# A change to a kernel

A Trainium2 kernel in Tile for eight cores. Each change is traced through the code before it is run; then its result is given, and at the end why.

## The inputs

From the reference program:

~~~python
kernel_name = 'mk_xattn_seq_d1_seqx_r2_4d67ff'
~~~

The reference program's inputs, by name, type and shape, before any split over the cores:

~~~text
x: bfloat16 [8, 224, 512]
ctx_1024: bfloat16 [8, 750, 512]
L0_xattn_Wq: bfloat16 [512, 512]
L0_xattn_bq: bfloat16 [512]
L0_xattn_Wk: bfloat16 [512, 512]
L0_xattn_bk: bfloat16 [512]
L0_xattn_Wv: bfloat16 [512, 512]
L0_xattn_bv: bfloat16 [512]
L0_xattn_Wo: bfloat16 [512, 512]
L0_xattn_bo: bfloat16 [512]
L0_xattn_gamma: bfloat16 [512]
L0_xattn_beta: bfloat16 [512]
~~~

## The kernel

This version passes the check below.

~~~python
import numpy as np
from concourse import mybir
import concourse.bass as bass
from concourse.replica_groups import get_dma_mask_from_physical, logical_to_physical_core_id
from concourse.libnrt import PhysicalAddress
BF = mybir.dt.bfloat16
F32 = mybir.dt.float32
ACT = mybir.ActivationFunctionType
ALU = mybir.AluOpType
B8 = ("core_a", "core_b", "hbm")
def input_shard_spec():
    return {"x": (B8, None, None), "ctx_1024": (B8, None, None)}
def kernel(tc, ins, outs):
    nc = tc.nc
    x, ctx = ins["x"], ins["ctx_1024"]
    out = outs[0]
    Wq, Wk, Wv, Wo = (ins["L0_xattn_W" + n] for n in "qkvo")
    bq, bk, bv, bo = (ins["L0_xattn_b" + n] for n in "qkvo")
    gamma, beta = ins["L0_xattn_gamma"], ins["L0_xattn_beta"]
    H, D, NK, KT = 16, 32, 750, 6
    QO, QN = (0, 126), (126, 98)
    OVER = KT * 128 - NK
    PIECES = tuple(
        (ch, rows, slice(256 * f, 256 * f + 256))
        for ch, n in enumerate(QN)
        for f in range(2)
        for rows in (slice(0, n // 2), slice(n // 2, n))
    )
    ZMAX = 1e18
    MK = 4
    SLOT = 2304
    SCALE = 1.0 / float(np.sqrt(np.float32(D)))
    with (
        tc.tile_pool(name="sb", bufs=1) as sb,
        tc.tile_pool(name="work", bufs=2) as wk,
        tc.tile_pool(name="psS", bufs=3, space=bass.MemoryType.PSUM) as psS,
        tc.tile_pool(name="psP", bufs=2, space=bass.MemoryType.PSUM) as psP,
    ):
        c2 = ctx[:, :, :].rearrange("b s d -> (b s) d")
        x2 = x[:, :, :].rearrange("b s d -> (b s) d")
        cT = sb.tile([128, 4, KT * 128], BF, name="cT")
        xT = sb.tile([128, 4, 224], BF, name="xT")
        WT = {n: sb.tile([128, 4, 512], BF, name="WT" + n) for n in "qkvo"}
        xin = sb.tile([128, 2, 512], BF, name="xin")
        w0 = {n: sb.tile([128, 512], BF, name="w0" + n) for n in "qk"}
        brow = sb.tile([8, 128], BF, name="brow")
        for i, bb in enumerate((bq, bk)):
            nc.gpsimd.dma_start(out=brow[4 * i : 4 * i + 4, :], in_=bb[:].rearrange("(t p) -> t p", p=128))
        nc.sync.dma_start(out=w0["k"][:], in_=Wk[0:128, :])
        nc.scalar.dma_start(out=xin[0 : QN[0], 0, :], in_=x2[0 : QN[0], :])
        nc.scalar.dma_start(out=w0["q"][:], in_=Wq[0:128, :])
        nc.scalar.dma_start(out=xin[0 : QN[1], 1, :], in_=x2[QO[1] : 224, :])
        for i, lo in enumerate((0, 256, NK - 256)):
            nc.sync.dma_start_transpose(out=cT[:, :, 256 * i : 256 * i + 256], in_=c2[lo : lo + 256, :])
        nc.sync.dma_start_transpose(out=WT["k"][:, :, 128:512], in_=Wk[128:512, :])
        nc.sync.dma_start_transpose(out=WT["q"][:, :, 128:512], in_=Wq[128:512, :])
        nc.sync.dma_start_transpose(out=WT["v"][:], in_=Wv[:, :])
        bvb = sb.tile([128, 512], BF, name="bvb")
        gab = sb.tile([128, 512], BF, name="gab")
        beb = sb.tile([128, 512], BF, name="beb")
        nc.sync.dma_start(out=bvb[:], in_=bv[:].partition_broadcast(128))
        nc.sync.dma_start_transpose(out=WT["o"][:], in_=Wo[:, :])
        nc.sync.dma_start(out=gab[:], in_=gamma[:].partition_broadcast(128))
        nc.sync.dma_start(out=beb[:], in_=beta[:].partition_broadcast(128))
        nc.scalar.preload_act_table_set("natural_log_exp_and_others")
        warm = sb.tile([128, 512], BF, name="warm")
        nc.vector.memset(warm[:], 0.0)
        ident = sb.tile([128, 128], BF, name="ident")
        nc.gpsimd.memset(ident[:], 0.0)
        nc.gpsimd.affine_select(
            out=ident[:], in_=ident[:], compare_op=ALU.not_equal, fill=1.0, base=0,
            pattern=[[-1, 128]], channel_multiplier=1,
        )
        idb = [sb.tile([n + 1, n], BF, name=f"idb{n}") for n in QN]
        for t, n in zip(idb, QN):
            nc.gpsimd.affine_select(
                out=t[:], in_=ident[0 : n + 1, 0:n], compare_op=ALU.not_equal, fill=1.0, base=-n,
                pattern=[[0, n]], channel_multiplier=1,
            )
        for a in range(2):
            nc.gpsimd.dma_start(out=xin[QN[a] : QN[a] + 1, a, :], in_=bo[:].unsqueeze(0))
        ones = sb.tile([128, 2, 32], BF, name="ones")
        nc.vector.memset(ones[:], 1.0)
        nc.vector.memset(ones[0:OVER, 1, :], 0.0)
        keep = sb.tile([128, 1], F32, name="keep")
        nc.vector.memset(keep[:], 1.0)
        nc.vector.memset(keep[0:OVER, :], 0.0)
        bvk = sb.tile([128, 512], BF, name="bvk")
        every = [sb.tile([n, 8, 512], BF, name=f"every{c}") for c, n in enumerate(QN)]
        redone = [sb.tile([n, 8, 512], BF, name=f"redone{c}") for c, n in enumerate(QN)]
        Va = sb.tile([128, KT, 512], BF, name="Va")
        P = sb.tile([128, 4 * KT, 4, 224], BF, name="P")
        KTt = sb.tile([128, 4, KT * 128], BF, name="KTt")
        AGAIN = slice(MK * 128, MK * 128 + OVER)
        nc.gpsimd.memset(KTt[:, :, AGAIN], 0.0)
        QT = sb.tile([128, 4, 224], BF, name="QT")
        bias = sb.tile([128, 8], F32, name="bias")
        epst = sb.tile([128, 1], F32, name="epst")
        nc.vector.memset(epst[:], 1e-5)
        L = sb.tile([128, 4, 224], F32, name="L")
        cs = sb.tile([128, 6], F32, name="cs")
        okc = sb.tile([128, 6], BF, name="okc")
        fl = sb.tile([16, 1], mybir.dt.int32, name="fl")
        flags = sb.tile([16, 8, 1], mybir.dt.int32, name="flags")
        anyf = sb.tile([1, 8], mybir.dt.int32, name="anyf")
        OT = sb.tile([128, 4, 224], BF, name="OT")
        wps = psS.tile([128, 2, 512], F32, name="S")
        def warm_up(k):
            for _ in range(k):
                nc.tensor.matmul(wps[:, 0, :], warm[:, 0:128], warm[:], start=True, stop=True)
        def t_x(a):
            n = QN[a]
            ps = psS.tile([128, 4, 512], BF, name="S")[:, :, 0:128]
            for c in range(4):
                nc.tensor.transpose(ps[:, c, 0:n], xin[0:n, a, c * 128 : (c + 1) * 128], ident[0:n, 0:n])
            (nc.vector.tensor_copy if a else nc.scalar.copy)(xT[:, :, QO[a] : QO[a] + n], ps[:, :, 0:n])
        def t_w0(n):
            ps = psS.tile([128, 4, 512], BF, name="S")[:, :, 0:128]
            for c in range(4):
                nc.tensor.transpose(ps[:, c, :], w0[n][:, c * 128 : (c + 1) * 128], ident[:])
            (nc.vector.tensor_copy if n == "k" else nc.scalar.copy)(WT[n][:, :, 0:128], ps[:])
        def t_bias():
            ps = psP.tile([128, 16], BF, name="mm")
            nc.tensor.transpose(ps[:, 0:8], brow[:], ident[0:8, 0:8])
            nc.vector.tensor_copy(bias[:], ps[:, 0:8])
        def q_proj(m):
            ps = psP.tile([128, 224], F32, name="mm")
            for c in range(4):
                nc.tensor.matmul(
                    ps[:], WT["q"][:, c, m * 128 : (m + 1) * 128], xT[:, c, :], start=(c == 0), stop=(c == 3)
                )
                yield 224
            if m == 0:
                nc.scalar.activation(QT[:, m, :], ps[:], ACT.Identity, bias=bias[:, m : m + 1])
            else:
                nc.vector.tensor_scalar(QT[:, m, :], ps[:], bias[:, m : m + 1], None, ALU.add)
        def k_proj(m, lo, n):
            parts = [(max(lo, a), min(lo + n, b)) for a, b in ((0, AGAIN.start), (AGAIN.stop, KT * 128))]
            parts = [slice(a, b) for a, b in parts if a < b]
            ps = psP.tile([128, n], F32, name="mm")
            for p in parts:
                to = ps[:, p.start - lo : p.stop - lo]
                for c in range(4):
                    nc.tensor.matmul(
                        to, WT["k"][:, c, m * 128 : (m + 1) * 128], cT[:, c, p], start=(c == 0), stop=(c == 3)
                    )
                    yield p.stop - p.start
            for p in parts:
                to = ps[:, p.start - lo : p.stop - lo]
                nc.vector.tensor_scalar(KTt[:, m, p], to, bias[:, 4 + m : 5 + m], None, ALU.add)
        def v_proj(kt):
            ps = psP.tile([128, 512], F32, name="mm")
            for c in range(4):
                nc.tensor.matmul(
                    ps[:], cT[:, c, kt * 128 : (kt + 1) * 128], WT["v"][:, c, :], start=(c == 0), stop=(c == 3)
                )
                yield 512
            if kt == MK:
                nc.vector.scalar_tensor_tensor(Va[:, kt, :], ps[:], keep[:], bvk[:], ALU.mult, ALU.add)
            else:
                nc.vector.tensor_tensor(Va[:, kt, :], ps[:], bvb[:], ALU.add)
        def s_unit(lo, hi, o=0, n=224):
            k = hi - lo
            ps = [psS.tile([128, 2, 512], F32, name="S") for _ in range(2)]
            for i in range(lo, hi):
                m, kt = divmod(i, KT)
                for j in range(4):
                    r = slice(32 * j, 32 * j + 32)
                    nc.tensor.matmul(
                        ps[j // 2][:, j % 2, (i - lo) * n : (i - lo + 1) * n],
                        KTt[r, m, kt * 128 : (kt + 1) * 128],
                        QT[r, m, o : o + n],
                        start=True,
                        stop=True,
                    )
            for h in range(2):
                yield
                nc.scalar.activation(
                    P[:, lo:hi, 2 * h : 2 * h + 2, o : o + n].rearrange("p i j q -> p j i q"),
                    ps[h][:, :, 0 : k * n].rearrange("p j (i q) -> p j i q", q=n),
                    ACT.Exp,
                    scale=SCALE,
                )
        def pv(ms, ch, pool=psP):
            n, o, k = QN[ch], QO[ch], len(ms)
            qs = slice(o, o + n)
            if pool is psP:
                acc = psP.tile([128, k, 2, n], F32, name="mm")
            else:
                acc = psS.tile([128, 2, 512], F32, name="S")[:, 0:k, 0 : 2 * n].rearrange("p m (z q) -> p m z q", z=2)
            passes = [
                (m, z, kt)
                for m in ms
                for z, kts in ((0, range(KT - 2)), (1, [*z_terms(m, ch), MK]))
                for kt in kts
            ]
            passes += [(m, 0, kt) for m in ms for kt in range(KT - 2, KT)]
            for i, (m, z, kt) in enumerate(passes):
                for j in range(4):
                    h = 4 * m + j
                    nc.tensor.matmul(
                        acc[32 * j : 32 * j + 32, m - ms[0], z, :],
                        ones[:, int(kt is MK), :] if z else Va[:, kt, 32 * h : 32 * h + 32],
                        (P[:, m * KT + kt] if isinstance(kt, int) else kt)[:, j, qs],
                        start=(i == 0),
                        stop=(kt is MK or (z == 0 and kt == KT - 1)),
                        skip_group_check=True,
                    )
                yield n
            mm = slice(ms[0], ms[0] + k)
            R = wk.tile([128, k, 128], F32, name=f"R{k}")
            nc.scalar.activation(L[:, mm, qs], acc[:, :, 1, :], ACT.Ln)
            yield 0
            nc.scalar.activation(
                R[:, 0:k, 0:n], L[:, mm, qs], ACT.Exp, scale=-1.0,
                accum_out=cs[:, 2 + ms[-1] : 3 + ms[-1]] if ch and ms[-1] != 2 else None,
            )
            yield 0
            nc.vector.tensor_tensor(OT[:, mm, qs], acc[:, :, 0, :], R[:, 0:k, 0:n], ALU.mult)
        Zs, Zb = [[sb.tile([128, 4, 224], BF, name=f"z{n}{m}") for m in range(4)] for n in "sb"]
        def z_terms(m, ch):
            if ch == 0 or m < 2:
                return [Zs[m]]
            return [Zs[2], Zb[2]] if m == 2 else [Zb[3], Zs[3], 5]
        def add(eng, z, m, a, b, qs, js=slice(0, 4)):
            p = [P[:, m * KT + t, js, qs] if isinstance(t, int) else t[:, js, qs] for t in (a, b)]
            eng.tensor_tensor(z[:, js, qs], p[0], p[1], ALU.add)
        def z_sum(U):
            V, G = nc.vector, nc.gpsimd
            if U < 8:
                for m in range(2):
                    k = U - 3 * m
                    if k == 2:
                        add(V, Zs[m], m, 0, 1, slice(0, 224))
                        add(G, Zb[m], m, 2, 3, slice(0, 224))
                    elif k == 3:
                        add(G, Zb[m], m, Zb[m], 5, slice(0, 224))
                    elif k == 4:
                        add(V, Zs[m], m, Zs[m], Zb[m], slice(0, 224))
            for ch in range(2):
                k, qs = U - 6 - 3 * ch, slice(QO[ch], QO[ch] + QN[ch])
                if k == 1:
                    add(V, Zs[2], 2, 0, 1, qs)
                    add(G, Zb[2], 2, 2, 3, qs)
                elif k == 2:
                    add(G, Zb[3], 3, 0, 1, qs)
                    add(G, Zb[2], 2, Zb[2], 5, qs)
                elif k == 3 and ch == 0:
                    add(V, Zs[2], 2, Zs[2], Zb[2], qs)
                    add(V, Zs[3], 3, 2, 3, qs)
                    add(G, Zb[3], 3, Zb[3], 5, qs)
                elif k == 4 and ch == 0:
                    add(V, Zs[3], 3, Zs[3], Zb[3], qs)
        zs = {}
        ys = [sb.tile([n, 512], BF, name=f"y{c}") for c, n in enumerate(QN)]
        def out_proj(ch, ms, fs=(0, 1), first=False, last=False):
            n, o = QN[ch], QO[ch]
            for f in fs:
                c = slice(256 * f, 256 * f + 256)
                if first:
                    zs[ch, f] = psP.tile([128, 256], F32, name="mm")[0:n]
                    nc.tensor.matmul(zs[ch, f], idb[ch][:], xin[0 : n + 1, ch, c], start=True, stop=False)
                    yield 256
                for m in ms:
                    nc.tensor.matmul(
                        zs[ch, f], OT[:, m, o : o + n], WT["o"][:, m, c], start=False, stop=(last and m == ms[-1])
                    )
                    yield 256
        def check_sum(col, ch, sign, ms=slice(0, 4)):
            z = L[:, ms, QO[ch] : QO[ch] + QN[ch]]
            junk = wk.tile([128, 4, 128], BF, name="junk")
            nc.scalar.activation(
                junk[:, 0 : z.shape[1], 0 : QN[ch]], z, ACT.Exp, scale=sign, accum_out=cs[:, col : col + 1]
            )
        def flag():
            nc.vector.tensor_scalar(okc[:], cs[:], ZMAX, None, ALU.is_le)
            count = psS.tile([128, 2, 512], F32, name="S")[0:16, 0, 0:1]
            for i in range(6):
                nc.tensor.matmul(count, ones[:, 0, 0:16], okc[:, i : i + 1], start=(i == 0), stop=(i == 5))
            yield
            nc.vector.tensor_scalar(fl[:], count, 128.0 * 6, None, ALU.is_lt)
        class Norm:
            def __init__(self, ch):
                self.ch, self.n = ch, QN[ch]
                shapes = {"st": [128, 2, 6], "mv": [128, 2], "rs": [128, 1], "t": [128, 512]}
                self.st, self.mv, self.rs, self.t = [wk.tile(v, F32, name=k)[0 : self.n] for k, v in shapes.items()]
            def stats(self):
                for f in range(2):
                    nc.vector.bn_stats(self.st[:, f], zs[self.ch, f])
                nc.vector.bn_aggr(self.mv, self.st)
            def center(self, f):
                c = slice(256 * f, 256 * f + 256)
                nc.vector.scalar_tensor_tensor(
                    self.t[:, c], zs[self.ch, f], self.mv[:, 0:1], gab[0 : self.n, c], ALU.subtract, ALU.mult
                )
            def ln(self):
                nc.scalar.activation(self.rs, self.mv[:, 1:2], ACT.Ln, bias=epst[0 : self.n])
            def exp(self):
                nc.scalar.activation(self.rs, self.rs, ACT.Exp, scale=-0.5)
            def y(self, f):
                c = slice(256 * f, 256 * f + 256)
                nc.vector.scalar_tensor_tensor(
                    ys[self.ch][:, c], self.t[:, c], self.rs, beb[0 : self.n, c], ALU.mult, ALU.add
                )
        E = mybir.EngineType
        def run(g):
            for _ in g:
                pass
        def chain(*gs):
            for g in gs:
                yield from g
        def fill(g, budget):
            while budget > 0:
                c = next(g, None)
                if c is None:
                    return
                budget -= c
        with tc.manual_schedule(engines={E.PE, E.Activation, E.DVE, E.Pool}):
            warm_up(6)
            t_w0("k")
            t_x(0)
            t_bias()
            warm_up(1)
            t_w0("q")
            t_x(1)
            run(k_proj(0, 0, 256))
            run(q_proj(0))
            run(k_proj(0, 256, 256))
            order = [k_proj(0, 512, 256), k_proj(1, 0, 384), k_proj(1, 384, 384), q_proj(1)]
            order += [k_proj(2, 0, 384), q_proj(2), k_proj(2, 384, 384), k_proj(3, 0, 384), q_proj(3)]
            order += [k_proj(3, 384, 384)] + [v_proj(kt) for kt in range(KT)]
            g = chain(*order)
            units = [(2 * i, 2 * i + 2, 0, 224) for i in range(6)]
            units += [(lo, lo + 4, QO[c], QN[c]) for c in range(2) for lo in (12, 16, 20)]
            for U, unit in enumerate(units):
                if U == len(units) - 1:
                    break
                run(s_unit(*unit))
                fill(g, {0: 2488, 1: 2360, 2: 2432, 3: 2232, 4: 1664}.get(U, SLOT))
                z_sum(U)
                if U == 3:
                    nc.gpsimd.tensor_copy(bvk[:], bvb[:])
                    nc.gpsimd.memset(bvk[0:OVER, :], 0.0)
                if U == 8:
                    nc.gpsimd.memset(flags[:], 0)
                    for e in every:
                        nc.gpsimd.memset(e[:, 0, 0:2], 0.0)
            run(g)
            n0, n1 = QN
            z_sum(U)
            run(pv((0, 1), 0))
            g2, g3 = pv((2,), 0), pv((3,), 0, psS)
            fill(g2, 8 * n0)
            fill(g3, 8 * n0)
            run(g2)
            run(g3)
            run(s_unit(*unit))
            add(nc.gpsimd, Zs[3], 3, 2, 3, slice(QO[1], 224))
            check_sum(0, 0, 1.0)
            for f in range(2):
                run(out_proj(0, [0, 1], (f,), first=True))
            for f in range(2):
                run(out_proj(0, [2, 3], (f,), last=True))
            g, g2, g3 = pv((0, 1), 1, psS), pv((2,), 1, psS), pv((3,), 1, psS)
            fill(g, 16 * n1)
            fill(g2, 9 * n1)
            fill(g3, 10 * n1)
            norm = Norm(0)
            norm.stats()
            norm.center(0)
            norm.center(1)
            norm.ln()
            next(g)
            norm.exp()
            next(g)
            norm.y(0)
            run(g)
            next(g2), next(g3), next(g2), next(g3)
            run(g2)
            run(g3)
            norm.y(1)
            run(out_proj(1, [], first=True))
            run(out_proj(1, [0, 1], (0,)))
            run(out_proj(1, [0], (1,)))
            run(out_proj(1, [2, 3], (0,), last=True))
            run(out_proj(1, [1, 2, 3], (1,), last=True))
            check_sum(2, 1, 1.0)
            check_sum(1, 0, -1.0)
            check_sum(4, 1, -1.0, slice(2, 3))
            norm, verdict = Norm(1), flag()
            norm.stats()
            next(verdict)
            norm.ln()
            norm.exp()
            norm.center(0)
            run(verdict)
            norm.y(0)
            norm.center(1)
            norm.y(1)
        def softmax_with_max():
            nc.vector.tensor_copy(KTt[:, :, AGAIN], KTt[:, :, AGAIN.start - OVER : AGAIN.start])
            for ch in range(2):
                n, o = QN[ch], QO[ch]
                for m in range(4):
                    acc = psP.tile([128, 128], F32, name="mm")
                    for j in range(4):
                        h = 4 * m + j
                        r = slice(32 * j, 32 * j + 32)
                        s = psS.tile([128, 2, 512], F32, name="S")
                        for hf in range(2):
                            nc.tensor.matmul(
                                s[0:n, hf, 0:384], QT[r, m, o : o + n], KTt[r, m, 384 * hf : 384 * hf + 384],
                                start=True, stop=True,
                            )
                        p = wk.tile([128, KT, 128], BF, name="slowp")
                        pt = wk.tile([128, KT, 128], BF, name="slowpt")
                        mx = wk.tile([128, 2], F32, name="slowm")
                        nc.vector.reduce_max(mx[0:n, 0:1], s[0:n, :, 0:384], axis=mybir.AxisListType.XY)
                        nc.vector.tensor_scalar(mx[0:n, 0:1], mx[0:n, 0:1], -SCALE, None, ALU.mult)
                        pf = p[0:n].rearrange("q t k -> q (t k)")
                        nc.scalar.activation(
                            pf.rearrange("q (f k) -> q f k", f=2), s[0:n, :, 0:384], ACT.Exp, bias=mx[0:n, 0:1], scale=SCALE
                        )
                        nc.vector.memset(p[0:n, MK, 0:OVER], 0.0)
                        nc.vector.reduce_sum(mx[0:n, 1:2], pf, axis=mybir.AxisListType.X)
                        nc.vector.reciprocal(mx[0:n, 1:2], mx[0:n, 1:2])
                        nc.vector.tensor_scalar(pf, pf, mx[0:n, 1:2], None, ALU.mult)
                        tp = psS.tile([128, KT, 128], BF, name="S")
                        for kt in range(KT):
                            nc.tensor.transpose(tp[:, kt, 0:n], p[0:n, kt, :], ident[0:n, 0:n])
                        nc.vector.tensor_copy(pt[:, :, 0:n], tp[:, :, 0:n])
                        for kt in range(KT):
                            nc.tensor.matmul(
                                acc[r, 0:n], Va[:, kt, 32 * h : 32 * h + 32], pt[:, kt, 0:n],
                                start=(kt == 0), stop=(kt == KT - 1),
                            )
                    nc.vector.tensor_copy(OT[:, m, o : o + n], acc[:, 0:n])
                run(out_proj(ch, [0, 1, 2, 3], first=True, last=True))
                norm = Norm(ch)
                norm.stats()
                norm.ln()
                norm.exp()
                for f in range(2):
                    norm.center(f)
                    norm.y(f)
        groups = [list(range(8))]
        NP = len(PIECES)
        with (
            tc.collective(
                replica_groups=groups, shared_outs=[e[:] for e in every + redone] + [flags[:]], sems=NP + 8
            ) as cc,
            tc.manual_schedule(engines={E.SP}),
        ):
            FLAGS, REDONE = cc.sems[NP], [None, *cc.sems[NP + 1 :]]
            def arms(engines):
                for arm in tc.SwitchCoreId(engines, n=128):
                    base = arm.logical - arm.logical % 8
                    yield arm.logical % 8, [logical_to_physical_core_id(base + r) for r in range(8)]
            def mask(rank, phys):
                return get_dma_mask_from_physical(phys[rank], phys[0])
            def send(dst, src, sem, rank, phys):
                to = PhysicalAddress.from_phys(phys[0])
                cc.remote_dma(
                    dst, src, remote_sem=sem, pid=to.pnc, routing_id=to.rid, dma_engine_mask=mask(rank, phys)
                )
            def send_piece(i, rank, phys):
                ch, rows, cols = PIECES[i]
                send(every[ch][rows, rank, cols], ys[ch][rows, cols], cc.sems[i], rank, phys)
            def own_rows(eng, ch, c=slice(0, 512)):
                eng.dma_start(out=out[0, QO[ch] : QO[ch] + QN[ch], c], in_=ys[ch][:, c])
            def receive(sem, into, phys):
                cc.wait_inc(sem, sum(mask(r, phys).bit_count() for r in range(1, 8)), acquire=[into])
            def receive_piece(i, phys):
                ch, rows, cols = PIECES[i]
                receive(cc.sems[i], every[ch][rows, :, cols], phys)
                to = slice(QO[ch] + rows.start, QO[ch] + rows.stop)
                nc.sync.dma_start(out=out[1:8, to, cols].rearrange("r p f -> p r f"), in_=every[ch][rows, 1:8, cols])
            def load(v, engines):
                return nc.values_load(v, engines=engines, min_val=0, max_val=7)
            for rank, phys in arms([E.Pool, E.SP]):
                if rank == 0:
                    cc.wait_entry_barrier(synchronizes=[e[:] for e in every + redone] + [flags[:]])
                    for i in range(NP):
                        if i == NP // 2:
                            own_rows(nc.sync, 1)
                            receive(FLAGS, flags[:], phys)
                        elif i in (0, 2):
                            own_rows(nc.sync, 0, PIECES[i][2])
                        receive_piece(i, phys)
                    for k in (4, 2, 1):
                        src = flags[0:1, :, 0] if k == 4 else anyf
                        nc.gpsimd.tensor_tensor(anyf[:, 0:k], src[:, 0:k], src[:, k : 2 * k], ALU.add)
                    with tc.If(load(anyf[0:1, 0:1], (E.Pool,)) != 0):
                        slow = [load(flags[0:1, r, 0:1], (E.Pool,)) for r in range(8)]
                        for r in range(1, 8):
                            with tc.If(slow[r] != 0):
                                cc.wait_inc(
                                    REDONE[r], 2 * mask(r, phys).bit_count(), acquire=[e[:, r] for e in redone]
                                )
                                for ch in range(2):
                                    nc.gpsimd.dma_start(
                                        out=out[r, QO[ch] : QO[ch] + QN[ch], :], in_=redone[ch][:, r, :]
                                    )
                else:
                    for i in range(NP):
                        if i == NP // 2:
                            send(flags[:, rank], fl[:], FLAGS, rank, phys)
                        send_piece(i, rank, phys)
            with tc.If(load(fl[0:1, 0:1], (E.PE, E.Activation, E.DVE, E.Pool)) != 0):
                softmax_with_max()
                for rank, phys in arms([E.Pool]):
                    for ch in range(2):
                        if rank == 0:
                            own_rows(nc.gpsimd, ch)
                        else:
                            send(redone[ch][:, rank], ys[ch][:], REDONE[rank], rank, phys)
~~~

## The check

Each version is built for the chip and then run in the instruction-level simulator with its race detector on. The run must end, and the outputs must be finite and agree with the reference within bounds. A version can fail by a data race, a semaphore race, a deadlock, NaN or inf, wrong values, a read of memory that it has not written, or a refusal by the build. The simulator fills memory that was never written with NaN and refuses most reads of bytes that still belong to an earlier tile. Tile gives a tile its slot at its first write; tiles of one tag take their slots in the order in which the code first writes them, while other ready work may be reordered; a deadlock over slots is found when the kernel is built. The race detector takes semaphore waits and drains, with what follows from them, as order. Queue order serves between TensorE's matmuls and transposes, except in the row-tile case below; on another engine it does not order a compute instruction's write after an earlier compute instruction's read, whatever the distance. It also counts as data races, when nothing orders them, two engines on one PSUM bank and 32-partition quadrant, reads included; two matmuls from different row tiles of one tiling mode into one bank and quadrant; and two Pool instructions in which different Q7 cores both read or both write the same 16 partitions, the cores being counted from each operand's start partition. A wait on an engine's compute instruction covers its earlier compute instructions. Most reads of SBUF or PSUM bytes last written under another tensor's name are refused, padding included.

## Change 1, to the kernel above

~~~diff
--- before.py
+++ after.py
@@ -181,13 +181,13 @@
                     ACT.Exp,
                     scale=SCALE,
                 )
-        def pv(ms, ch, pool=psP):
+        def pv(ms, ch, into=None):
             n, o, k = QN[ch], QO[ch], len(ms)
             qs = slice(o, o + n)
-            if pool is psP:
+            if into is None:
                 acc = psP.tile([128, k, 2, n], F32, name="mm")
             else:
-                acc = psS.tile([128, 2, 512], F32, name="S")[:, 0:k, 0 : 2 * n].rearrange("p m (z q) -> p m z q", z=2)
+                acc = into[:, 0:k, 0 : 2 * n].rearrange("p m (z q) -> p m z q", z=2)
             passes = [
                 (m, z, kt)
                 for m in ms
@@ -202,7 +202,7 @@
                         acc[32 * j : 32 * j + 32, m - ms[0], z, :],
                         ones[:, int(kt is MK), :] if z else Va[:, kt, 32 * h : 32 * h + 32],
                         (P[:, m * KT + kt] if isinstance(kt, int) else kt)[:, j, qs],
-                        start=(i == 0),
+                        start=(i == 0 or (into is not None and z == 0 and kt == 0)),
                         stop=(kt is MK or (z == 0 and kt == KT - 1)),
                         skip_group_check=True,
                     )
@@ -221,7 +221,7 @@
         def z_terms(m, ch):
             if ch == 0 or m < 2:
                 return [Zs[m]]
-            return [Zs[2], Zb[2]] if m == 2 else [Zb[3], Zs[3], 5]
+            return [Zs[2], Zb[2]] if m == 2 else [2, 3, 5, Zb[3]]
         def add(eng, z, m, a, b, qs, js=slice(0, 4)):
             p = [P[:, m * KT + t, js, qs] if isinstance(t, int) else t[:, js, qs] for t in (a, b)]
             eng.tensor_tensor(z[:, js, qs], p[0], p[1], ALU.add)
@@ -349,22 +349,24 @@
             n0, n1 = QN
             z_sum(U)
             run(pv((0, 1), 0))
-            g2, g3 = pv((2,), 0), pv((3,), 0, psS)
+            banks = psS.tile([128, 2, 512], F32, name="S")
+            g2, g3 = pv((2,), 0, banks[:, 0:1]), pv((3,), 0, banks[:, 1:2])
             fill(g2, 8 * n0)
             fill(g3, 8 * n0)
             run(g2)
             run(g3)
             run(s_unit(*unit))
-            add(nc.gpsimd, Zs[3], 3, 2, 3, slice(QO[1], 224))
             check_sum(0, 0, 1.0)
             for f in range(2):
                 run(out_proj(0, [0, 1], (f,), first=True))
             for f in range(2):
                 run(out_proj(0, [2, 3], (f,), last=True))
-            g, g2, g3 = pv((0, 1), 1, psS), pv((2,), 1, psS), pv((3,), 1, psS)
+            g, g2, g3 = (
+                pv(ms, 1, psS.tile([128, 2, 512], F32, name="S")) for ms in ((0, 1), (2,), (3,))
+            )
             fill(g, 16 * n1)
             fill(g2, 9 * n1)
-            fill(g3, 10 * n1)
+            fill(g3, 11 * n1)
             norm = Norm(0)
             norm.stats()
             norm.center(0)
~~~

### Trace

1. The hunks in order.
 - `pv` takes `into=None` in place of `pool`. With `into`, `acc` is a view of a tile that the caller makes.
 - `start` becomes true also at `z == 0 and kt == 0` when `into` is given.
 - `z_terms(3, 1)` goes from `[Zb[3], Zs[3], 5]` to `[2, 3, 5, Zb[3]]`.
 - In the tail, `g2` and `g3` of chunk 0 share one `S` tile, `banks`, one bank each; `g2` leaves tag `mm`.
 - The Pool `add` into `Zs[3]` for chunk 1 goes.
 - The three chunk 1 accumulators get `S` tiles in a generator expression.
 - The budget of `g3` becomes `11 * n1`.

2. Hunk 1, the views. `banks` is [128, 2, 512] fp32, 4 KiB per partition, two banks. `banks[:, 1:2]` followed by `into[:, 0:k, 0 : 2 * n]` with k=1, n=126 gives columns 0..251 of bank 1, split into z and q. For `(0, 1)` on chunk 1, k=2 and n=98, so m=0 lies in bank 0 and m=1 in bank 1, columns 0..195. Every index `m - ms[0]` is 0 or 1 and within k. Each matmul output stays inside one bank. The shapes match `L[:, mm, qs]` and `R[:, 0:k, 0:n]`.

3. Start flags, chunk 0. For `(2,)` the passes are z=0 with kt 0..3, z=1 with `Zs[2]` and MK, then z=0 with kt 4, 5. Start falls on the first pass, once for each j, on quadrant j. The Trainium skill's PSUM page says that a first matmul clears the bits of its whole bank over the quadrants it writes, and no others. The first z=1 matmul then finds clear bits and overwrites; later ones add. Would the start of `g3` clear partial sums of `g2`? They are in different banks, so no.

4. Start flags, chunk 1, `(0, 1)`. The order is m=0: z=0 kt 0..3, `Zs[0]`, MK; then m=1 likewise; then kt 4, 5 of both. Starts fall at (0,0,0) and (1,0,0), the latter being the first pass into bank 1. No second start falls in a bank already in use.
 Before the change, bank 1 got no start. A score unit of four 98-column blocks with `start=True` each leaves bits set only on columns 294..391, so columns 0..195 were clear; that explains how the earlier version held. The new flag makes that independent of the slot's history.

5. Does the new `kt == 0` test misfire on a tile or on a z=1 entry? `z == 0` comes before it, and z=0 passes hold only integers. In the z=1 list for m=3 the integers 2, 3, 5 meet `isinstance(kt, int)` and select `P[:, 18 + kt]`. `kt is MK` is true only for 4, so 2, 3 and 5 use `ones[:, 0]` and only MK uses the masked ones. `stop` for z=1 still falls on MK.

6. Hunk 3, the denominator. m=3 on chunk 1 needs kt 0..5 once each, kt 4 masked. The loop breaks at U=11 and `z_sum(U)` then runs with U=11, so k for ch=1 is 11 - 6 - 3 = 2, giving `add(G, Zb[3], 3, 0, 1, qs)`. Those P blocks are i=18, 19, in unit 10 (16..19), written before. Is `Zb[3]` of chunk 1 also given block 5? That add stands under `k == 3 and ch == 0`, which covers chunk 0 columns only. The sum is therefore {0,1} + 2 + 3 + 5 + 4: complete, nothing twice.

7. First writes behind the new reads. P blocks 20, 21, 23 of chunk 1 come from the last `s_unit(*unit)` (lo=20, hi=24), whose two ACT exponentials write j 0..1 and j 2..3. They are emitted before the matmuls of `g3`, and the dependency is tracked on tile P, so TensorE gets a wait. P is not rewritten afterwards.
 The removed Pool add took with it only writes of `Zs[3]` columns 126..223. Their sole reader was the old `z_terms(3, 1)`. Chunk 0 still reads columns 0..125, made at U=9 and U=10.

8. Budgets. Chunk 1 m=3 has 4 + 5 + 2 = 11 passes, and `11 * n1` stops `fill` right after the eleventh yield. m=2 has 4 + 3 + 2 = 9, and `(0, 1)` has 12 + 4 = 16. The next `next(g3)` thus emits the Ln, the following one the Exp, and `run(g3)` the multiply. Chunk 0 has 4 + 2 + 2 = 8 each, matching `8 * n0`.

9. Slots of tag `S` (three). `banks` is first written in `fill(g2, ...)`. It takes one slot; the last `s_unit` takes two, freed by the exponentials of unit 10, which precede on ACT. Then `g`, `g2`, `g3` take three. They need the two score tiles after their exponentials, and `banks` after its last multiply, all emitted earlier on ACT and DVE.
 Does making three tiles at once alter the order? A slot is given at first write, and the fills write `g`, `g2`, `g3` in call order. `flag` takes the next one after those multiplies. No wait points forward, so no cycle appears.

10. Slots of tag `mm` (two). With `g2` gone, the sequence is `pv((0, 1), 0)`, `zs[0,0]`, `zs[0,1]`, `zs[1,0]`, `zs[1,1]`. The first `zs` needs a projection slot freed earlier, the second needs the multiply of `pv((0, 1), 0)`. The later pair waits for `norm.center(0)` and `center(1)`, both emitted before. Each `zs` opens with `start=True`, so which slot it lands in does not matter.

11. Bank conflicts in `banks`. All matmuls of both banks are issued before either Ln. In bank 0, ACT reads z=1, then the Exp makes R, and DVE reads bank 0 only after R; the wait on the Exp covers the earlier Ln. Could the Ln of `g3` on ACT meet the multiply of `g2` on DVE? They are on banks 1 and 0. On chunk 1, `(0, 1)` reads both its banks with a single Ln, and DVE follows through R in the same way.
 The matmuls use all 128 rows and differ in column tile only, so row-tile pairs do not arise within `pv`. Score matmuls from row tiles j=0..3 still go to four separate banks, and `banks` is a different slot.

12. Legality. The moving operands are bf16 P slices in SBUF and the outputs fp32 PSUM, as TensorE allows. The tiles carry `name="S"`, so the pool tag is unchanged, with no growth in space. No semaphore or remote transfer is touched, and the slow path uses neither `pv` nor `z_terms`.

13. Weighing. No fault was found. The riskiest new access is the pair of accumulators sharing `banks`, closed by `banks[:, 0:1]` and `banks[:, 1:2]` being whole separate banks, each with its own start. Next is the direct read of P blocks 20, 21 and 23, closed by `run(s_unit(*unit))` ahead of it. The forecast is a pass.

Verdict before the run: it passes the check (chance of passing: 92 in 100).

### Result

The version passed the check.

## Why change 1 passed

A near version read memory that it had not written, or went out of bounds:

~~~text
concourse.bass_interp.WorkerFailure: Worker process crashed during simulation: 1 (exit code 1), 2 (exit code 1), 3 (exit code 1), 4 (exit code 1), 5 (exit code 1), 6 (exit code 1), 7 (exit code 1), 8 (exit code 1)
Worker 1 raised RuntimeError: Attempt to read data for psum tensor S_728 (id: 54) accessed memory that's potentially conflicting with
- S_621 (line 352, id: 49)
(The other workers' errors are in this exception's `raised`, and on stderr.)
~~~

From that version to this one:

~~~diff
--- before.py
+++ after.py
@@ -203,5 +203,5 @@
                         ones[:, int(kt is MK), :] if z else Va[:, kt, 32 * h : 32 * h + 32],
                         (P[:, m * KT + kt] if isinstance(kt, int) else kt)[:, j, qs],
-                        start=(i == 0),
+                        start=(i == 0 or (into is not None and z == 0 and kt == 0)),
                         stop=(kt is MK or (z == 0 and kt == KT - 1)),
                         skip_group_check=True,
~~~

The place most easily broken is bank 1 of the chunk 1 accumulator for m=0 and m=1. `banks` puts `g3` of chunk 0 in its bank 1, columns 0..251, and that leaves the written-bits of those columns set. Tag `S` has three slots: after `banks` come two score tiles, then the (0, 1) accumulator, so it reuses the slot of `banks`, as the conflict in the message confirms. Its m=1 sums lie in bank 1, columns 0..195.

The near version has only `start=(i == 0)`, which clears bank 0. The PSUM page states that a start clears only its own bank and that a matmul without one adds where the bit is set. So the m=1 matmul reads the old sums. The message agrees: `S_728` conflicts with `S_621` of line 352, which is `banks = psS.tile(...)`. What `S_728` is, the message does not print, but the line that differs changes one pass alone, the first of m=1 in the chunk 1 (0, 1) accumulator, so it is that one.

The passing version adds `(into is not None and z == 0 and kt == 0)`, true for m=1 at its first pass, before anything else is written to bank 1.

The original kernel also had `start=(i == 0)`. There the chunk 0 accumulator used bank 0 only, and bank 1 still held a score unit's bits, set on columns 294..391 alone. On the chip the near version would add stale sums (not run).

The trace in hindsight. The forecast was right. Step 4 decided it: bank 1 gets its own start at (1,0,0), and the score blocks' columns 294..391 explain the earlier kernel. Steps 4 and 9 were not joined: `g3` of chunk 0 leaves bits on columns 0..251 of bank 1 in `banks`, whose slot the (0, 1) accumulator takes, so the new start is needed rather than merely safer. Step 13 names `banks` as the riskiest access but for the split between its banks, not for its reuse. The pass settles the doubts over slots, budgets and the direct reads of P.

To carry over. When a change moves accumulators to other banks of a shared PSUM tag, check for each bank and quadrant of each later tile in that slot which written-bits the previous tile leaves, and that, where they may be set on the columns to be summed, the first matmul into that bank and quadrant has its own start.
